# A change to a kernel

A Trainium2 kernel in raw Bass. Each change is traced through the code before it is run; then its result is given, and at the end why.

## The inputs

From the reference program:

~~~python
kernel_name = 'mk_decoder_preln_d1_seqx_r8_6ef2df'
~~~

The reference program's inputs, by name, type and shape:

~~~text
x: float32 [8, 256, 128]
ctx_1024: float32 [8, 1601, 128]
mask_Bx1x1xS2_ff0: float32 [8, 1, 1, 1601]
L0_attn_Wq: float32 [128, 128]
L0_attn_Wk: float32 [128, 128]
L0_attn_Wv: float32 [128, 128]
L0_attn_Wo: float32 [128, 128]
L0_attn_rel_emb: float32 [32, 16]
L0_xattn_cq_w: float32 [128, 128]
L0_xattn_cq_b: float32 [128]
L0_xattn_ck_w: float32 [128, 128]
L0_xattn_ck_b: float32 [128]
L0_xattn_cv_w: float32 [128, 128]
L0_xattn_cv_b: float32 [128]
L0_xattn_co_w: float32 [128, 128]
L0_xattn_co_b: float32 [128]
L0_xattn_co_g: float32 [128]
L0_xattn_co_be: float32 [128]
L0_xattn_sq_w: float32 [128, 128]
L0_xattn_sq_b: float32 [128]
L0_xattn_sk_w: float32 [128, 128]
L0_xattn_sk_b: float32 [128]
L0_xattn_sv_w: float32 [128, 128]
L0_xattn_sv_b: float32 [128]
L0_xattn_so_w: float32 [128, 128]
L0_xattn_so_b: float32 [128]
L0_xattn_so_g: float32 [128]
L0_xattn_so_be: float32 [128]
L0_xattn_fi_w: float32 [128, 512]
L0_xattn_fi_b: float32 [512]
L0_xattn_fo_w: float32 [512, 128]
L0_xattn_fo_b: float32 [128]
L0_xattn_fo_g: float32 [128]
L0_xattn_fo_be: float32 [128]
L0_ffn_w_gate: float32 [128, 8]
L0_ffn_w_gate_up: float32 [8, 128, 1024]
L0_ffn_w_down: float32 [8, 512, 128]
~~~

## The kernel

This version passes the check below. Parts that the changes do not touch are left out, as marked.

~~~python
import numpy as np
import concourse.bass as bass
from concourse import mybir
from contextlib import ExitStack
F32 = mybir.dt.float32
F32R = mybir.dt.float32r
BF16 = mybir.dt.bfloat16
U32 = mybir.dt.uint32
I32 = mybir.dt.int32
ALU = mybir.AluOpType
ACT = mybir.ActivationFunctionType
AX = mybir.AxisListType
B, S, D = 8, 256, 128
H, HD = 16, 8
NCTX = 1601
TOK = B * S
NT = TOK // 128
QT = S // 128
PAIRS = H // 2
HALF, ROW_TERMS, ROW_MASK = 64, 3, 51
SELF_ROWS, CROSS_ROWS = 51, 54
# ... lines 22 to 37 left out
CTX_TILES = (NCTX + 127) // 128
LAST_BATCH = B - 1
MASK_COLS, MASK_REST = divmod(B * NCTX, 128)
# ... lines 41 to 61 left out
class Build:
# ... lines 63 to 67 left out
    def sb(self, name, shape, dt=F32, stack=None):
        self.names += 1
        return (stack or self.stack).enter_context(self.nc.sbuf_tensor(f"{name}_{self.names}", shape, dt))
    def sem(self, name, stack):
# ... lines 72 to 74 left out
        self.sems.append(self.nc.alloc_semaphore(f"{name}_{self.names}"))
        return self.sems[-1]
    def lasting(self, name, stack):
        self.names += 1
        s = self.nc.alloc_semaphore(f"{name}_{self.names}")
# ... lines 80 to 85 left out
def allocate(k):
    nc = k.nc
    k.X = k.sb("X", [128, NT, D])
# ... lines 89 to 107 left out
    k.HALF = k.sb("HALF", [128, NT])
    k.BANK = [k.stack.enter_context(nc.psum_tensor(f"bank{i}", [128, 512], F32)) for i in range(8)]
    k.RING = [bank[:, :] for bank in k.BANK]
    k.PO, k.PX = k.BANK[6], k.BANK[7]
    def dram(name, shape, dt):
        return nc.dram_tensor(name, shape, dt, kind="Internal")
# ... lines 114 to 117 left out
    k.dC = dram("ctx_k_parts", [B, 2, 4 * HD + 3, PAIRS, NCTX], BF16)
# ... lines 119 to 123 left out
    k.dMask = dram("mask_parts", [3, B * NCTX], BF16)
ROW = {n: i for i, n in enumerate(["cv_b", "co_b", "co_g", "co_be", "sv_b", "so_b", "so_g", "so_be",
# ... lines 126 to 130 left out
def zeros(k, shape, ones=False):
    return bass.AP(tensor=k.ins["fills"].tensor, offset=int(ones) * (TOK // 2),
                   ap=[[0, n] for n in shape] + [[1, TOK // 2]])
# ... lines 134 to 143 left out
def load_queries(k, sp, n, c, sem, pairs=slice(0, PAIRS), halves=(0, 1)):
    load_terms(k, sp, k.dQ[n], k.QP, RUNS_Q, c, sem, pairs, halves)
def load_keys(k, sp, n, c, sem, pairs=slice(0, PAIRS), halves=(0, 1)):
    load_terms(k, sp, k.dK[n], k.KP, RUNS_K, c, sem, pairs, halves)
# ... lines 148 to 154 left out
def load_terms(k, sp, dram, rows, runs, c, sem, pairs, halves):
    tokens = slice(512 * c, 512 * (c + 1))
    for s in halves:
        r = HALF * s + ROW_TERMS
# ... lines 159 to 162 left out
def store_terms(sp, dram, parts, c, sem):
    for s in range(2):
        sp.dma_start(dram.ap()[s].rearrange("(a d) p n -> (d p) a n", a=3)[:, :, 512 * c:512 * (c + 1)],
                     parts[HALF * s:HALF * (s + 1), :, 512 * c:512 * (c + 1)]).then_inc(sem, 16)
NTILES = CTX_TILES
def batch_of(g):
    return divmod(g, PAIRS)
def head_sums(k, bank, slot_of, b, kinds=(0, 1)):
# ... lines 171 to 186 left out
def join_and_measure(k, v, g, out, projected, other, sems):
    added, stats, meanvar, eps_added = sems
    nc, four = k.nc, slice(4 * g, 4 * g + 4)
# ... lines 190 to 199 left out
def root(k, pl, g, eps_added, rstd):
    four = slice(4 * g, 4 * g + 4)
    pl.wait_ge(eps_added, g + 1)
    k.nc.gpsimd.tensor_tensor(k.RSTD[:, four], k.RSTD[:, four], k.HALF[:, four], ALU.pow).then_inc(rstd, 1)
class Front:
# ... lines 205 to 208 left out
    def __init__(self, k, st):
# ... lines 210 to 221 left out
        self.REST = k.sb("rest", [H, NREL], stack=st)
# ... lines 223 to 298 left out
    def scalar(self, act):
        k, nc, I = self.k, self.k.nc, self.k.ins
# ... lines 301 to 309 left out
        nc.scalar.copy(self.REST[:, :], k.RING[0][0:H, 0:NREL]).then_inc(self.table_taken, 1)
# ... lines 311 to 345 left out
    def vector(self, v):
        k, nc = self.k, self.k.nc
        nc.vector.memset(self.MASK[:, MASK_COLS:], 0.0).then_inc(self.mask_cleared, 1)
        def measure(g):
            v.wait_ge(self.x_in[g], 16)
            for t in range(4 * g, 4 * g + 4):
                nc.vector.bn_stats(k.STAT[:, t, :], k.X[:, t, :]).then_inc(self.stats, 1)
# ... lines 353 to 358 left out
        def normalise(g):
            v.wait_ge(self.rstd, g + 1)
            for t in range(4 * g, 4 * g + 4):
                nc.vector.tensor_scalar(k.Y[:, t, :], k.X[:, t, :], k.MV[:, t, 0:1], k.RSTD[:, t:t + 1],
# ... lines 363 to 374 left out
        split_parts(v, nc.vector, self.table_split, 0, [self.FPARTS[:, a, 0:NREL] for a in range(3)], self.REST[:, :])
# ... lines 376 to 388 left out
        what, c = self.ITEMS[i]
# ... lines 390 to 393 left out
    def gpsimd(self, pl):
        k, nc = self.k, self.k.nc
        def find_root(g):
            four = slice(4 * g, 4 * g + 4)
            pl.wait_ge(self.eps_added, g + 1)
            nc.gpsimd.tensor_tensor(k.RSTD[:, four], k.RSTD[:, four], k.HALF[:, four], ALU.pow).then_inc(self.rstd, 1)
        nc.gpsimd.memset(self.FPARTS[:, :, NREL:PITCH], 0.0).then_inc(self.pad_set, 1)
        nc.gpsimd.memset(k.HALF[:, :], -0.5).then_inc(self.half_set, 1)
# ... lines 402 to 419 left out
    def wait_for_tables(self, eng, p):
        for n, pairs in enumerate(self.GROUPS):
# ... lines 422 to 428 left out
        what, c = self.ITEMS[i]
# ... lines 430 to 432 left out
    def sync(self, sp, qk_in, sums):
        k, I = self.k, self.k.ins
        x = I["x"].rearrange("b (q p) d -> p (b q) d", p=128)
        for g in range(4):
            sp.dma_start(k.X[:, 4 * g:4 * g + 4, :], x[:, 4 * g:4 * g + 4, :]).then_inc(self.x_in[g], 16)
        sp.dma_start(self.ANTI, I["constants"][:, 128:256]).then_inc(self.anti_in, 16)
        sp.wait_ge(self.mask_cleared, 1)
        rest = 128 * MASK_COLS
        for dst, src in [(self.BROW[0:1, :, :], I["column_b"].unsqueeze(0)), (self.QKW, I["qk_w"].rearrange("w p n -> p w n")),
                         (self.MASK[:, 0:MASK_COLS], bass.AP(tensor=I["mask"].tensor, offset=0,
                                                             ap=[[MASK_COLS, 128], [1, MASK_COLS]])),
                         (self.MASK[0:1, MASK_COLS:], bass.AP(tensor=I["mask"].tensor, offset=rest,
# ... lines 445 to 447 left out
        for s in range(2):
            fill_group(k, sp, k.QP, HALF * s, False, slice(0, 512), self.rows_set)
            fill_group(k, sp, k.KP, HALF * s, True, slice(0, 512), self.rows_set)
        sp.wait_ge(self.table_taken, 1)
        sp.dma_start(k.dF.ap()[:, 0:NREL], self.F).then_inc(self.sums_stored, 16)
        def load_tables(n):
            heads = slice(2 * self.GROUPS[n][0], 2 * self.GROUPS[n][-1] + 2)
# ... lines 455 to 458 left out
        def load_sums(n):
            heads = slice(2 * self.GROUPS[n][0], 2 * self.GROUPS[n][-1] + 2)
# ... lines 461 to 472 left out
        early, late = slice(0, PAIRS // 2), slice(PAIRS // 2, PAIRS)
# ... lines 474 to 487 left out
        for c in range(1, 4):
            for s in range(2):
                tokens = slice(512 * c, 512 * (c + 1))
                fill_group(k, sp, k.QP, HALF * s, False, tokens, self.rows_rest)
                fill_group(k, sp, k.KP, HALF * s, True, tokens, self.rows_rest)
# ... lines 493 to 500 left out
        def place_mask(b):
            for s in range(2):
                src = bass.AP(tensor=flat.tensor, offset=b * NCTX, ap=[[0, PAIRS], [B * NCTX, 3], [1, NCTX]])
# ... lines 504 to 527 left out
class Middle:
# ... lines 529 to 558 left out
            nc.tensor.matmul(k.RING[4 + i % 4], k.WQK[:, WQ["S"] + (what == "k"), :], k.XT[:, 512 * c:512 * (c + 1)],
                             start=True, stop=True).then_inc(self.made, 1)
# ... lines 561 to 633 left out
        what, c = self.ITEMS[i]
# ... lines 635 to 646 left out
    def prepare(self, i):
        k = self.k
        x, row, four = (k.Y, "so_b", slice(4 * i, 4 * i + 4)) if i < 4 else (k.X, "fo_be", slice(4 * i - 16, 4 * i - 12))
# ... lines 650 to 652 left out
        what, c = self.ITEMS[i]
# ... lines 654 to 656 left out
    def sync(self, sp, qk_in, sums):
        k = self.k
        take, spread, give, place = sums
        for s in range(2):
            fill_rows(k, sp, k.QP, HALF * s, False, self.rows_set)
# ... lines 662 to 664 left out
        for pairs, done in ((slice(0, PAIRS // 2), self.first_in), (slice(PAIRS // 2, PAIRS), self.rest_in)):
# ... lines 666 to 685 left out
def phase_self(k, name):
# ... lines 687 to 689 left out
    GRAIN, PM, SCORE = [k.BANK[0], k.BANK[1], k.PX], k.BANK[2], k.BANK[3:6]
# ... lines 691 to 715 left out
    turn = {x: n for n, x in enumerate(turns)}
    def grain_bank(what, n):
        return GRAIN[turn[what, n] % 3]
    with ExitStack() as st:
# ... lines 720 to 730 left out
        MG = k.sb("MG", [128, 3, 2, 2, QT], stack=st)
        MN = k.sb("MN", [128, 3, 2, 2, QT], stack=st)
# ... lines 733 to 775 left out
        def copy_maxima(copy, eng, u, heads, done):
            b, p = batch_of(2 * u)
            eng.wait_ge(m_turned, u + 1)
            for s in heads:
                rows = slice(HALF * s, HALF * s + 3)
                last = copy(k.QP[rows, p:p + 2, b * S:(b + 1) * S],
# ... lines 782 to 784 left out
        def _(pe):
# ... lines 786 to 793 left out
            def half(s):
                return slice(HALF * s, HALF * s + SELF_ROWS)
            def wait_for_grain(u, i):
                b, p = batch_of(2 * u + i // 2)
# ... lines 798 to 807 left out
            def grain_product(u, i, bank, qt):
                b, p = batch_of(2 * u + i // 2)
                a, rows = b * S + 128 * qt, half(1 - i % 2)
                last = nc.tensor.matmul(bank[:, S * qt:S * (qt + 1)], k.QP[rows, p, a:a + 128],
                                        k.KP[rows, p, b * S:(b + 1) * S], start=True, stop=True)
                if qt == QT - 1:
                    last.then_inc(grain_made, 1)
            def grain(u, i):
                if u < 2:
                    bank = wait_for_grain(u, i)
                    for qt in range(QT):
                        grain_product(u, i, bank, qt)
            def scores(u, i):
                n, s = 4 * u + i, i % 2
                b, p = batch_of(2 * u + i // 2)
# ... lines 823 to 827 left out
                for c in range(4 if bias else 0):
                    table = k.U[:, 2 * p + s, 0:S]
                    both = bass.AP(tensor=table.tensor, offset=table.offset + 224 - 32 * c,
                                   ap=[table.ap[0], [-128, QT], [1, S]])
# ... lines 832 to 838 left out
                for t in range(QT):
                    a = b * S + 128 * t
                    last = nc.tensor.matmul(bank[:, S * t:S * (t + 1)], k.KP[half(s), p, a:a + 128],
                                            k.QP[half(s), p, b * S:(b + 1) * S], start=not bias,
                                            stop=(not bias or t == QT - 1), skip_group_check=bias)
                    if t == QT - 1:
                        last.then_inc(s_ready, 1)
                    if u + 2 < UNITS:
                        grain_product(u + 2, i, ahead, t)
            def values(u, i):
# ... lines 849 to 853 left out
                for t in range(QT):
                    for c in range(4):
                        b, p = batch_of(2 * u + c // 2)
                        last = nc.tensor.matmul(k.PO[32 * c:32 * c + HD + 1, 0:S],
                                                k.VPS[:, QT * b + t, 2 * p + c % 2, :],
                                                PT[(4 * u + c) % 8][:, S * t:S * (t + 1)],
                                                start=(t == 0), stop=(t == QT - 1), skip_group_check=True)
                last.then_inc(pv_done, 1)
            def max_rows(u, i):
# ... lines 863 to 870 left out
                for pair in range(2):
                    for s in range(2):
                        for q in range(QT):
                            c = S * pair + 128 * q
                            last = nc.tensor.transpose(out[HALF * s:HALF * s + 3, c:c + 128],
# ... lines 876 to 892 left out
        def _(act):
# ... lines 894 to 912 left out
        def _(v):
            front.vector(v)
            def maxima(u, i):
# ... lines 916 to 931 left out
                if bias:
                    nc.vector.memset(TOUCH[0:1, n % 2:n % 2 + 1], 0.0)
                    for q in range(QT):
                        last = nc.vector.tensor_tensor_reduce(
                            out=JUNK[:, 2 * (n % 2) + q, :], in0=bank[:, S * q:S * (q + 1)],
                            in1=k.UQ[:, 2 * p + s, 128 * q:128 * q + S][:, ::-1], scale=1.0, scalar=-3.0e38,
                            op0=ALU.add, op1=ALU.max, accum_out=MG[:, u % 3, j, s, q:q + 1])
                    last.then_inc(grain_read, 1)
                else:
                    nc.vector.tensor_reduce(MN[:, u % 3, j, s, :], bank[:, :].rearrange("p (q n) -> p q n", q=QT),
                                            AX.X, ALU.max, negate=True).then_inc(grain_read, 1)
            def negate(u, i):
                v.wait_ge(grain_read, 4 * u + 4)
                if u >= 3:
                    v.wait_ge(max_split, 4 * (u - 2))
                nc.vector.tensor_scalar(MN[:, u % 3, :, :, :], MG[:, u % 3, :, :, :], -1.0, None,
                                        ALU.mult).then_inc(neg_ready, 1)
            def reciprocals(b, i):
                v.wait_ge(sums_in, 16 * (b + 1))
                if b > 0:
                    v.wait_ge(rec_out, 16 * b)
                nc.vector.reciprocal(SUMS[:, 1, :], SUMS[:, 0, :]).then_inc(compact_done, 1)
            def scale(b, i):
                v.wait_ge(rec_in, 16 * (b + 1))
                v.wait_ge(sums_turned, b + 1)
                nc.vector.tensor_tensor(k.CAT[:, b * S:(b + 1) * S], grain_bank("c", b)[:, 0:S], REC,
                                        ALU.mult).then_inc(sums_done, 1)
            def divide_last(b, i):
                bank = grain_bank("c", b)
                v.wait_ge(sums_turned, b + 1)
                v.wait_ge(sums_done, b)
                nc.vector.reciprocal(REC, bank[:, S:2 * S]).then_inc(rec_done, 1)
                v.wait_ge(rec_done, 1)
                nc.vector.tensor_tensor(k.CAT[:, b * S:(b + 1) * S], bank[:, 0:S], REC,
                                        ALU.mult).then_inc(sums_done, 1)
            actions = {"g": maxima, "r": reciprocals, "c": scale, "e": divide_last}
            if bias:
                actions["neg"] = negate
            else:
                actions["m"] = lambda u, i: copy_maxima(nc.vector.tensor_copy, v, u, (1,), m_rows_second)
            run(dve_plan, actions)
        @block.gpsimd
        def _(pl):
            front.gpsimd(pl)
            nc.gpsimd.memset(ZERO[:, :], 0.0).then_inc(zero_made, 1)
            pl.wait_ge(zero_made, 1)
            def copy(out, x):
                return nc.gpsimd.tensor_tensor(out, x, ZERO[:, :].broadcast_to(list(x.shape)), ALU.add)
            def split_maxima(u, i):
                if bias:
                    pl.wait_ge(neg_ready, u + 1)
                else:
                    pl.wait_ge(grain_read, 4 * u + 4)
                if u >= 3:
                    pl.wait_ge(m_turned, u - 2)
                x = MN[:, u % 3, :, :, :].rearrange("p j s q -> p (j s q)")
                parts = [MP[:, u % 3, :, a] for a in range(3)]
                copy(parts[0], x).then_inc(max_split, 1)
                pl.wait_ge(max_split, 4 * u + 1)
                nc.gpsimd.tensor_tensor(x, x, parts[0], ALU.subtract).then_inc(max_split, 1)
                pl.wait_ge(max_split, 4 * u + 2)
                copy(parts[1], x).then_inc(max_split, 1)
                pl.wait_ge(max_split, 4 * u + 3)
                nc.gpsimd.tensor_tensor(parts[2], x, parts[1], ALU.subtract).then_inc(max_split, 1)
                if not bias and UNITS // 2 <= u < UNITS // 2 + 8:
                    front.prepare(u - UNITS // 2)
            run(pool_plan, {"split": split_maxima})
# ... lines 999 to 1007 stand in the diff
    plan = []
    for j in range(T):
        t = j + LEAD
        plan.append(("s", t % T, t // T))
        if t % T == T - 2:
            plan.append(("h", T - 1, t // T))
        if j in (5, 10) and rounds:
            plan.append(rounds[j // 10])
        if j == 1 and p < 3:
            plan.append((("e", "r", "c")[p], 0, 0))
        if j in bursts:
            if bursts[j] == 1:
                plan.append(("m", 0, 1))
# ... lines 1021 to 1033 stand in the diff
def cross_steps(actions):
    for step in range(-2, B * PAIRS + 1):
        b, p = divmod(step, PAIRS)
        for what, i, ahead in cross_plan(p):
            if what not in actions:
                continue
            if what in ("T", "K", "V"):
                if 0 <= b < LAST_BATCH:
                    actions[what](b + 1, i)
            elif what in "rc":
                if 0 < b < B:
                    actions[what](b - 1, i)
            elif what == "e":
                if b == B:
                    actions[what](b - 1, i)
            elif 0 <= step + ahead < B * PAIRS:
                actions[what](step + ahead, i)
def cross_ring():
    turns = [(what, 0, i) for what in "TKV" for i in range(4)]
    cross_steps({what: lambda unit, i, what=what: turns.append((what, unit, i)) for what in "smceTKV"})
# ... lines 1054 to 1064 stand in the diff
    GRAIN, RING = k.BANK[0:4], [k.BANK[4], k.BANK[5], k.PX]
    NG = len(GRAIN)
    TURNS = cross_ring()
    turn = {x: n for n, x in enumerate(TURNS)}
    def bank_of(what, unit, i):
        return RING[turn[what, unit, i] % 3]
    fours = [list(range(t, min(t + 4, T))) for t in range(0, T, 4)]
    LOADS = 16 * 2 * 3
    Q_LOADS = 16 * 2 * len(RUNS_Q)
    with ExitStack() as st:
        VP = [k.sb(f"VP{i}", [128, T, H, HD + 1], stack=st) for i in range(2)]
        own = k.sb("PT", [128, NP - 2, 2 * S], stack=st)
        xt = k.XT[:, :].rearrange("p (r n) -> p r n", r=4)
        PT = [own[:, i, :] for i in range(NP - 2)] + [xt[:, 2, :], xt[:, 3, :]]
        KF = xt[:, 0:2, :]
        OT = k.sb("OT", [128, NO, S], stack=st)
        MG = k.sb("MG", [128, 4, 4, 4], stack=st)
        MN = k.sb("MN", [128, 4, 4], stack=st)
        MP = k.sb("MP", [128, 4, 4, 3], BF16, stack=st)
        REC = k.sb("REC", [128, S], stack=st)
        SUMS = k.sb("SUMS", [128, 4, SEGMENT], stack=st)
        ZERO = k.sb("ZERO", [128, 1], stack=st)
        CN = k.sb("CN", [128, T, D], stack=st)
        CT = k.sb("CT", [128, T * 128], stack=st)
        KPARTS = k.sb("KPARTS", [128, 3, N], BF16, stack=st)
        KF0 = OT[:, 0:4, :].rearrange("p (c j) n -> p c (j n)", c=2)
        QF = k.CAT[:, :].rearrange("p (c n) -> p c n", c=4)
        QPARTS = own[:, :, :].bitcast(BF16).rearrange("p r n -> p (r n)").rearrange("p (a n) -> p a n", a=3)
        def sem(n):
            return k.sem(n, st)
        m_ready, m_read = sem("m_ready"), sem("m_read")
        neg_ready, max_split, m_turned, m_rows = sem("neg_ready"), sem("max_split"), sem("m_turned"), sem("m_rows")
        s_ready, exp_done, pv_done = sem("s_ready"), sem("exp_done"), sem("pv_done")
        o_read, sums_turned, rec_done, sums_done = sem("o_read"), sem("sums_turned"), sem("rec_done"), sem("sums_done")
        sums_out, sums_in, sums_added = sem("sums_out"), sem("sums_in"), sem("sums_added")
        compact_done, rec_out, rec_in = sem("compact_done"), sem("rec_out"), sem("rec_in")
        qk_in = [sem(f"qk_in{c}") for c in range(4)]
        vp_set, zero_made, psum_cleared = sem("vp_set"), sem("zero_made"), sem("psum_cleared")
        ctx_in, ctx_turned, ctx_t_taken = sem("ctx_in"), sem("ctx_turned"), sem("ctx_t_taken")
        k_made, k_taken, k_split, k_stored = sem("k_made"), sem("k_taken"), sem("k_split"), sem("k_stored")
        v_made, v_taken = sem("v_made"), sem("v_taken")
        k_first, q_made, q_taken, q_stored = sem("k_first"), sem("q_made"), sem("q_taken"), sem("q_stored")
        q_split = [sem("q_split_first"), sem("q_split_rest")]
        rows_set, late_in, first_half = sem("rows_set"), sem("late_in"), sem("first_half")
        k_rest, projected, added, stats, meanvar = (sem(n) for n in ("k_rest", "projected", "added", "stats", "meanvar"))
        eps_added, rstd, normed, y_turned, x_taken = (sem(n) for n in
                                                      ("eps_added", "rstd", "normed", "y_turned", "x_taken"))
        kp_in = [sem(f"kp_in{p}") for p in range(PAIRS)]
        block = st.enter_context(nc.Block())
        @block.tensor
        def _(pe):
            def take_bank(what, unit, i):
                n = turn[what, unit, i]
                if n >= 3:
                    old, a, j = TURNS[n - 3]
                    if old == "s":
                        pe.wait_ge(exp_done, T * a + j + 1)
                    elif old == "m":
                        pe.wait_ge(m_rows, a + 1)
                    elif old in "ce":
                        pe.wait_ge(sums_done, a + 1)
                    elif old == "T":
                        pe.wait_ge(ctx_t_taken, 4 * a + j + 1)
                    elif old == "K":
                        pe.wait_ge(k_taken, 4 * a + j + 1)
                    else:
                        pe.wait_ge(v_taken, 4 * a + j + 1)
                return RING[n % 3]
# ... lines 1133 to 1140 stand in the diff
                    pe.wait_ge(rows_set, 16 * 12)
                    pe.wait_ge(q_taken, 4)
                if p == 0 and u == 0 and b % 2 == 0:
# ... lines 1144 to 1151 stand in the diff
                    pe.wait_ge(m_rows, g + 1)
                if i == T - 1:
                    pe.wait_ge(first_half, g + 1)
                    tile_product(g, i, 1, bank_of("s", g, i), 1).then_inc(s_ready, 1)
                    return
                bank = take_bank("s", g, i)
                tile_product(g, i - i % 2, i % 2, bank, 0)
                tile_product(g, i - i % 2 + 1, i % 2, bank, 1).then_inc(s_ready, 1)
            def tile_product(g, t, s, bank, at):
                b, p = batch_of(g)
                half = slice(HALF * s, HALF * s + CROSS_ROWS)
                return nc.tensor.matmul(bank[0:rows[t], S * at:S * (at + 1)], k.KP[half, p, 128 * t:128 * t + rows[t]],
                                        k.QP[half, p, b * S:(b + 1) * S], start=True, stop=True)
            def last_tile(g, i):
                tile_product(g, i, 0, take_bank("s", g, i), 0).then_inc(first_half, 1)
            def values(g, i):
                b, p = batch_of(g)
                pe.wait_ge(exp_done, T * g + V_BURSTS[i][-1] + 1)
                if i == 0:
                    if g > 0:
                        pe.wait_ge(o_read, g)
                    if p == 0:
                        pe.wait_ge(v_taken, 4 * (b + 1))
                for t in V_BURSTS[i]:
                    for s in range(2):
                        n, at = (t - t % 2 + s, t % 2) if t < T - 1 else (t, s)
                        spans = [(t % 2, 0, S)] if t < T - 1 else [(0, 0, S // 2), (1, S // 2, S // 2)]
                        for half, q, w in spans:
                            c = 2 * half + s
                            last = nc.tensor.matmul(k.PO[32 * c:32 * c + HD + 1, q:q + w],
                                                    VP[b % 2][0:rows[t], t, 2 * p + s, :],
                                                    PT[(T * g + n) % NP][0:rows[t], S * at + q:S * at + q + w],
                                                    start=(t < 2), stop=(t >= T - 3), skip_group_check=True)
                last.then_inc(pv_done, 1)
            def max_rows(g, i):
                pe.wait_ge(max_split, 4 * (g + 1))
                out = take_bank("m", g, i)[:, :].bitcast(BF16)
                for j in range(4):
                    r = HALF * (j // 2)
                    last = nc.tensor.transpose(out[r:r + 3, 128 * (j % 2):128 * (j % 2 + 1)], MP[:, g % 4, j, :],
                                               k.IDB[:, :])
                last.then_inc(m_turned, 1)
            def batch_values(b, i):
                pe.wait_ge(o_read, PAIRS * (b + 1))
                head_sums(k, take_bank("c", b, i), lambda g: OT[:, g % NO, :], b, (0,)).then_inc(sums_turned, 1)
            def last_values(b, i):
                pe.wait_ge(o_read, PAIRS * (b + 1))
                head_sums(k, take_bank("e", b, i), lambda g: OT[:, g % NO, :], b).then_inc(sums_turned, 1)
            def turn_context(b, i):
                if i == 0:
                    pe.wait_ge(ctx_in, 32 * (b + 1))
                bank = take_bank("T", b, i)
                for j, t in enumerate(fours[i]):
                    m = rows[t]
                    last = nc.tensor.transpose(bank[:, 128 * j:128 * j + m], CN[0:m, t, :], k.ID[0:m, 0:m])
                last.then_inc(ctx_turned, 1)
            def make_keys(b, i):
                if i == 0:
                    pe.wait_ge(ctx_t_taken, 4 * (b + 1))
                bank = take_bank("K", b, i)
                a, w = chunks[i]
                nc.tensor.matmul(bank[:, 0:w], k.WQK[:, WQ["C"] + 1, :], CT[:, a:a + w],
                                 start=True, stop=True).then_inc(k_made, 1)
            def make_values(b, i):
                bank = take_bank("V", b, i)
                for j, t in enumerate(fours[i]):
# ... lines 1218 to 1221 left out
            prepare = {"T": turn_context, "K": make_keys, "V": make_values}
            def project_self(g):
                for j in range(4):
                    t = 4 * g + j
                    last = nc.tensor.matmul(GRAIN[g][:, 128 * j:128 * (j + 1)], k.CAT[:, 128 * t:128 * (t + 1)],
                                            k.WVO[:, 1, :], start=True, stop=True)
                last.then_inc(projected, 1)
            def turn_normed(g):
                pe.wait_ge(added, g + 1)
                pe.wait_ge(normed, 4 * (g + 1))
                for j in range(4):
                    last = nc.tensor.transpose(GRAIN[g][:, 128 * j:128 * (j + 1)], k.Y[:, 4 * g + j, :], k.ID[:, :])
                last.then_inc(y_turned, 1)
            def make_queries(g):
                pe.wait_ge(x_taken, g + 1)
                nc.tensor.matmul(GRAIN[g][:, :], k.WQK[:, WQ["C"], :], k.XT[:, 512 * g:512 * (g + 1)],
# ... lines 1238 to 1260 left out
            cross_steps({"s": scores, "h": last_tile, "g": grain, "v": values, "m": max_rows, "c": batch_values,
                         "e": last_values, "T": turn_context, "K": make_keys, "V": make_values})
        @block.scalar
        def _(act):
            def exponentials(g, t):
                n = T * g + t
                act.wait_ge(s_ready, n + 1)
                if n >= NP:
                    old, tile = divmod(n - NP, T)
                    act.wait_ge(pv_done, NV * old + burst_of[tile] + 1)
                nc.scalar.activation(PT[n % NP][0:rows[t], :], bank_of("s", g, t)[0:rows[t], :],
                                     ACT.Exp).then_inc(exp_done, 1)
            def place_maxima(g, i):
                b, p = batch_of(g)
                act.wait_ge(m_turned, g + 1)
                for s in range(2):
                    half_m = slice(HALF * s, HALF * s + 3)
                    last = nc.scalar.copy(k.QP[half_m, p, b * S:(b + 1) * S],
                                          bank_of("m", g, i)[:, :].bitcast(BF16)[half_m, 0:S])
                last.then_inc(m_rows, 1)
            def read_sums(g, i):
                act.wait_ge(pv_done, NV * (g + 1))
                if g >= NO:
                    act.wait_ge(sums_turned, (g - NO) // PAIRS + 1)
                    act.wait_ge(sums_out, 16 * PAIRS * ((g - NO) // PAIRS + 1))
                nc.scalar.copy(OT[:, g % NO, :], k.PO[:, 0:S]).then_inc(o_read, 1)
            def take_turned(b, i):
                act.wait_ge(ctx_turned, 4 * b + i + 1)
                w = min(512, N - 512 * i)
                nc.scalar.copy(CT[:, 512 * i:512 * i + w], bank_of("T", b, i)[:, 0:w]).then_inc(ctx_t_taken, 1)
            def take_keys(b, i):
                act.wait_ge(k_made, 4 * b + i + 1)
                if b > 1 or i >= 2 and b == 1:
                    act.wait_ge(k_split, 4 * (4 * (b - 1) + i - 1))
                a, w = chunks[i]
                nc.scalar.activation(KF[:, i % 2, 0:w], bank_of("K", b, i)[:, 0:w], ACT.Identity,
                                     bias=k.COLS[:, COL["ck"]:COL["ck"] + 1]).then_inc(k_taken, 1)
            def take_first_keys(i):
                act.wait_ge(k_made, i + 1)
                if i >= 2:
                    act.wait_ge(k_first, 3 * (i - 1))
                a, w = chunks[i]
                for out in (KF0[:, i % 2, 0:w], KPARTS[:, SLOT_K[0], a:a + w]):
                    last = nc.scalar.activation(out, bank_of("K", 0, i)[:, 0:w], ACT.Identity,
                                                bias=k.COLS[:, COL["ck"]:COL["ck"] + 1])
                last.then_inc(k_taken, 1)
            def take_normed(g):
                act.wait_ge(y_turned, g + 1)
                nc.scalar.copy(k.XT[:, 512 * g:512 * (g + 1)], GRAIN[g][:, :]).then_inc(x_taken, 1)
            def take_queries(g):
                act.wait_ge(q_made, g + 1)
                for out in (QF[:, g, :], QPARTS[:, SLOT_Q[0], 512 * g:512 * (g + 1)]):
                    last = nc.scalar.activation(out, GRAIN[g][:, :], ACT.Identity, scale=SCALE,
                                                bias=k.COLS[:, 8 + COL["cq"]:9 + COL["cq"]])
                last.then_inc(q_taken, 1)
            for i in range(4):
                take_turned(0, i)
            take_normed(0)
            take_first_keys(0)
            take_queries(0)
            take_first_keys(1)
            take_normed(1)
            take_queries(1)
            take_first_keys(2)
            take_first_keys(3)
            for g in range(2, 4):
                take_normed(g)
                take_queries(g)
            act.wait_ge(q_stored, 32 * 4)
            act.wait_ge(k_first, 6)
            act.wait_ge(k_rest, 6)
            cross_steps({"s": exponentials, "m": place_maxima, "o": read_sums, "T": take_turned, "K": take_keys})
        @block.vector
        def _(v):
# ... lines 1335 to 1346 stand in the diff
                    v.wait_ge(max_split, 4 * (g - 3))
                nc.vector.tensor_reduce(MN[:, g % 4, :], MG[:, g % 4, :, :], AX.X, ALU.max,
                                        negate=True).then_inc(neg_ready, 1)
            def reciprocals(b, i):
                v.wait_ge(sums_in, 32 * (b + 1))
                nc.vector.tensor_tensor(SUMS[:, 2, :], SUMS[:, 0, :], SUMS[:, 1, :], ALU.add).then_inc(sums_added, 1)
                v.wait_ge(sums_added, b + 1)
                if b > 0:
                    v.wait_ge(rec_out, 16 * b)
                nc.vector.reciprocal(SUMS[:, 3, :], SUMS[:, 2, :]).then_inc(compact_done, 1)
            def scale(b, i):
                v.wait_ge(rec_in, 16 * (b + 1))
                v.wait_ge(sums_turned, b + 1)
                nc.vector.tensor_tensor(k.CAT[:, b * S:(b + 1) * S], bank_of("c", b, i)[:, 0:S], REC[:, :],
                                        ALU.mult).then_inc(sums_done, 1)
            def divide_last(b, i):
                bank = bank_of("e", b, i)
                v.wait_ge(sums_turned, b + 1)
                v.wait_ge(sums_done, b)
                nc.vector.reciprocal(REC[:, :], bank[:, S:2 * S]).then_inc(rec_done, 1)
                v.wait_ge(rec_done, 1)
                nc.vector.tensor_tensor(k.CAT[:, b * S:(b + 1) * S], bank[:, 0:S], REC[:, :],
                                        ALU.mult).then_inc(sums_done, 1)
            def take_values(b, i):
                bank = bank_of("V", b, i)
                v.wait_ge(v_made, 4 * b + i + 1)
                if i == 0 and b >= 2:
                    v.wait_ge(pv_done, NV * PAIRS * (b - 1))
                for j, t in enumerate(fours[i]):
                    m = rows[t]
                    last = nc.vector.tensor_tensor(VP[b % 2][0:m, t, :, 0:HD],
                                                   bank[0:m, 128 * j:128 * (j + 1)].rearrange("p (h d) -> p h d", h=H),
                                                   k.ROWS[0:m, ROW["cv_b"], :].rearrange("p (h d) -> p h d", h=H),
                                                   ALU.add)
                last.then_inc(v_taken, 1)
            def measure(g):
                v.wait_ge(projected, g + 1)
                join_and_measure(k, v, g, k.X, GRAIN[g][:, :], k.X, (added, stats, meanvar, eps_added))
            def normalise(g):
                v.wait_ge(rstd, g + 1)
                for t in range(4 * g, 4 * g + 4):
                    nc.vector.tensor_scalar(k.Y[:, t, :], k.X[:, t, :], k.MV[:, t, 0:1], k.RSTD[:, t:t + 1],
                                            ALU.subtract, ALU.mult).then_inc(normed, 1)
            def split_queries(g):
                v.wait_ge(q_taken, g + 1)
                split_lower(v, nc.vector, q_split[0], 3 * g,
                            [QPARTS[:, a, 512 * g:512 * (g + 1)] for a in SLOT_Q], QF[:, g, :])
            def split_first_keys(i):
                a, w = chunks[i]
                v.wait_ge(k_taken, i + 1)
                split_lower(v, nc.vector, k_first, 3 * i, [KPARTS[:, j, a:a + w] for j in SLOT_K], KF0[:, i % 2, 0:w])
            measure(0)
            measure(1)
            normalise(0)
            measure(2)
            normalise(1)
            split_queries(0)
            split_first_keys(0)
            measure(3)
            split_first_keys(1)
            normalise(2)
            split_queries(1)
            normalise(3)
# ... lines 1410 to 1415 left out
        def _(pl):
            nc.gpsimd.memset(ZERO[:, :], 0.0).then_inc(zero_made, 1)
            pl.wait_ge(zero_made, 1)
            def copy(out, x):
                return nc.gpsimd.tensor_tensor(out, x, ZERO[:, :].broadcast_to(list(x.shape)), ALU.add)
# ... lines 1421 to 1432 left out
            def split_keys(b, i):
# ... lines 1434 to 1436 left out
                a, w = chunks[i]
# ... lines 1438 to 1446 left out
            def split_first_keys(i):
                a, w = chunks[i]
# ... lines 1449 to 1468 left out
            for g in range(4):
                four = slice(4 * g, 4 * g + 4)
# ... lines 1471 to 1473 left out
        def _(sp):
            ctx = k.ins["ctx"].rearrange("b n d -> (b n) d")
            dC = k.dC.ap()
            full = NCTX // 128
            def load_context(b):
                sp.dma_start(CN[:, 0:full, :], ctx[bass.ds(b * NCTX, full * 128), :]
                             .rearrange("(t p) d -> p t d", p=128)).then_inc(ctx_in, 16)
                sp.dma_start(CN[0:rows[full], full, :],
                             ctx[bass.ds(b * NCTX + full * 128, rows[full]), :]).then_inc(ctx_in, 16)
            def store_parts(b):
# ... lines 1484 to 1488 left out
                for s in range(2):
                    half = slice(HALF * s, HALF * (s + 1))
                    sp.dma_start(dC[b, s, HD:4 * HD, :, :].rearrange("(a d) p n -> (d p) a n", a=3),
                                 KPARTS[half, :, :]).then_inc(k_stored, 16)
                    sp.dma_start(dC[b, s, 0:HD, :, :].rearrange("d p n -> (d p) n"),
                                 KPARTS[half, SLOT_K[0], :]).then_inc(k_stored, 16)
                sp.wait_ge(k_stored, 64 * (b + 1))
            def load_keys(b, p):
                for s in range(2):
                    r = HALF * s + ROW_TERMS
                    sp.dma_start(k.KP[r:r + 4 * HD, p, 0:N], dC[b, s, 0:4 * HD, p, :]).then_inc(kp_in[p], 16)
                    sp.dma_start(k.KP[r + 4 * HD:r + 6 * HD, p, 0:N],
                                 dC[b, s, 2 * HD:4 * HD, p, :]).then_inc(kp_in[p], 16)
                    sp.dma_start(k.KP[r + 6 * HD:r + 6 * HD + 3, p, 0:N],
# ... lines 1503 to 1505 left out
            def take_sums(g):
                b, p = batch_of(g)
# ... lines 1508 to 1511 left out
            def spread_sums(b):
# ... lines 1513 to 1515 left out
                for half in range(2):
                    src = bass.AP(tensor=k.dHalves.ap().tensor, offset=2 * S * half,
                                  ap=[[4 * S, PAIRS], [SEGMENT, 2 * S // SEGMENT], [1, SEGMENT]])
                    sp.dma_start(SUMS[:, half, :], src).then_inc(sums_in, 16)
# ... lines 1520 to 1536 left out
            for s in range(2):
                m, mask = HALF * s, HALF * s + ROW_MASK
                fill_rows(k, sp, k.QP, m, False, rows_set)
                fill_rows(k, sp, k.QP, mask, True, rows_set)
# ... lines 1541 to 1559 left out
            for b in range(LAST_BATCH):
# ... lines 1561 to 1566 left out
                for p in range(PAIRS):
                    sp.wait_ge(s_ready, T * (PAIRS * b + p + 1))
# ... lines 1569 to 1575 left out
def phase_tail(k):
    nc = k.nc
    with ExitStack() as st:
# ... lines 1579 to 1588 left out
        NG = NT // 4
        JOIN, TURNED, WIDE = k.RING[0:2], k.RING[2], k.RING[3:5]
        block = st.enter_context(nc.Block())
        @block.sync
        def _(sp):
# ... lines 1594 to 1602 left out
        def _(pe):
# ... lines 1604 to 1618 left out
            def widen(g):
                pe.wait_ge(taken, g + 1)
                for f in range(FT):
# ... lines 1622 to 1624 left out
                    nc.tensor.matmul(WIDE[i % 2], k.FI[:, 128 * f:128 * (f + 1)], k.XT[:, 512 * g:512 * (g + 1)],
                                     start=True, stop=True).then_inc(wide_made, 1)
            def narrow(g):
                pe.wait_ge(added, NG + g - 1)
# ... lines 1629 to 1635 left out
            def gate(g):
                pe.wait_ge(last_normed, g + 1)
                pe.wait_ge(taken, NG)
# ... lines 1639 to 1669 left out
        def _(act):
# ... lines 1671 to 1673 left out
            def take_wide(g):
                if g >= 2:
                    act.wait_ge(projected, NG + g - 1)
                for f in range(FT):
                    i = FT * g + f
                    act.wait_ge(wide_made, i + 1)
                    nc.scalar.activation(GE[:, g % 2, f, :], WIDE[i % 2], ACT.Gelu,
# ... lines 1681 to 1709 left out
        def _(v):
            def measure(n, g, x):
# ... lines 1712 to 1717 left out
                four = slice(4 * g, 4 * g + 4)
                nc.vector.tensor_scalar(k.RSTD[:, four], k.MV[:, four, 1], EPS, None, ALU.add).then_inc(eps_added, 1)
            def join(i, n, g, residual):
                four = slice(4 * g, 4 * g + 4)
# ... lines 1722 to 1738 left out
            def normalise_last(n, g):
                v.wait_ge(rstd, n + 1)
                for t in range(4 * g, 4 * g + 4):
                    last = nc.vector.tensor_scalar(k.Y[:, t, :], k.X[:, t, :], k.MV[:, t, 0:1], k.RSTD[:, t:t + 1],
                                                   ALU.subtract, ALU.mult)
                last.then_inc(last_normed, 1)
            for g in range(NG):
                join(g, g, g, k.Y)
                normalise(g, g, g, "so_g", k.Y, lambda t: k.ROWS[:, ROW["so_be"], :], normed)
            for g in range(NG):
                n = NG + 2 * g
                v.wait_ge(biased, g + 1)
                join(NG + g, n, g, RES)
                if g >= 1:
                    normalise_last(n - 1, g - 1)
                normalise(NG + g, n, g, "fo_g", k.X, lambda t: k.X[:, t, :], summed)
                v.wait_ge(summed, g + 1)
                measure(n + 1, g, k.X)
            normalise_last(3 * NG - 1, NG - 1)
        @block.gpsimd
        def _(pl):
            def find_root(n, g):
                four = slice(4 * g, 4 * g + 4)
                pl.wait_ge(eps_added, n + 1)
                nc.gpsimd.tensor_tensor(k.RSTD[:, four], k.RSTD[:, four], k.HALF[:, four], ALU.pow).then_inc(rstd, 1)
            def add_bias(g):
                four = slice(4 * g, 4 * g + 4)
# ... lines 1766 to 1769 left out
            for g in range(NG):
# ... lines 1771 to 1773 left out
            for g in range(NG):
                for n in (NG + 2 * g, NG + 2 * g + 1):
# ... lines 1776 to 1800 left out
def low_part(k, pl, i):
    e, j = divmod(i, 3)
    raw, high = weight_piece(k, e, j, 0)
    _, out = weight_piece(k, e, j, 1)
    pl.wait_ge(k.w_high, i + 1)
    k.nc.gpsimd.tensor_tensor(out, raw, high, ALU.subtract).then_inc(k.w_low, 1)
def phase_experts(k):
    nc = k.nc
    with ExitStack() as st:
# ... lines 1810 to 1880 left out
        def _(sp):
# ... lines 1882 to 1885 left out
            for c, (t0, t1) in enumerate(ENDS_AT):
                sp.dma_start(YF[:, t0:t1, :, :], rows[:, t0:t1, :, :]).then_inc(y_in[c], 16)
            out = k.out.rearrange("b (q p) d -> p (b q) d", p=128)
            for c, (t0, t1) in enumerate(ENDS_AT):
                sp.wait_ge(added, c + 1)
                sp.dma_start(out[:, t0:t1, :], k.X[:, t0:t1, :]).then_inc(out_done, 16)
            sp.wait_ge(out_done, 16 * len(ENDS_AT))
        @block.tensor
        def _(pe):
# ... lines 1895 to 1916 left out
            def up(j, e):
                pe.wait_ge(x_low, j + 1)
                for bank, free, n0, made in ((G_BANK, silu_done, 0, g_made), (U_BANK, ac_done, FF, u_made)):
                    if j >= 2:
                        pe.wait_ge(free, j - 1)
                    for n, (a, b) in enumerate(((0, 0), (0, 1), (1, 0))):
# ... lines 1923 to 1962 left out
        def _(act):
# ... lines 1964 to 1968 left out
            for c in range(2):
                half = slice(NT * c, NT * (c + 1))
                nc.scalar.activation(VALUES[:, half, 1, :], IN_TILE[:, half, :], ACT.Copy,
# ... lines 1972 to 2000 left out
        def _(v):
# ... lines 2002 to 2009 left out
            then(V.tensor_reduce(MX[:, :], lg, AX.X, ALU.max))
# ... lines 2011 to 2016 left out
            then(V.tensor_reduce(DEN[:, :], LG[:, :, :], AX.X, ALU.add))
# ... lines 2018 to 2036 left out
            then(V.tensor_reduce(TILES[:, :], OVER[:, :, :], AX.X, ALU.add))
            then(V.tensor_tensor(BEFORE[:, :, :], TILES[:, :].unsqueeze(1).broadcast_to([128, E, E]),
                                 BELOW[:, :, :], ALU.mult))
            then(V.tensor_reduce(FIRST[:, :], BEFORE[:, :, :], AX.X, ALU.add))
# ... lines 2041 to 2044 left out
            then(V.tensor_reduce(POS[:, :].rearrange("p (c t) -> p c t", c=2), PLACES[:, :, :, :], AX.X, ALU.add))
# ... lines 2046 to 2062 left out
            then(V.tensor_reduce(OWNER[:, :], PAST[:, :, :], AX.X, ALU.add))
            V.tensor_copy(OWNERI[:, :], OWNER[:, :]).then_inc(owners, 1)
            v.wait_ge(listed, 1)
            then(V.tensor_reduce(CODE[:, :], X_BANK[:, 0:2 * NS].rearrange("p (v s) -> p s v", v=2), AX.X, ALU.add))
# ... lines 2067 to 2090 left out
            def take(j):
# ... lines 2092 to 2094 left out
                V.tensor_reduce(YR[:, j % YRS, :], Y_BANK[j % 2][:, 0:2 * D].rearrange("p (a d) -> p d a", a=2),
                                AX.X, ALU.add).then_inc(y_taken, 1)
# ... lines 2097 to 2106 left out
            for c, (t0, t1) in enumerate(ENDS_AT):
                v.wait_ge(y_in[c], 16)
                for t in range(t0, t1):
                    V.scalar_tensor_tensor(out=k.X[:, t, :], in0=YF[:, t, 0, :], scalar=GATES[:, t, 0:1],
                                           in1=k.X[:, t, :], op0=ALU.mult, op1=ALU.add).then_inc(first_added, 1)
                v.wait_ge(second, t1)
                v.wait_ge(first_added, t1)
                V.tensor_tensor(k.X[:, t0:t1, :], k.X[:, t0:t1, :], YF[:, t0:t1, 1, :], ALU.add).then_inc(added, 1)
        @block.gpsimd
        def _(pl):
# ... lines 2117 to 2150 left out
def program(nc, ins, out):
    k = Build(nc, ins, out)
    with k.stack:
        allocate(k)
        with ExitStack() as st:
            k.KP = k.sb("KP", [128, PAIRS, TOK], BF16, stack=st)
            k.QP = k.sb("QP", [128, PAIRS, TOK], BF16, stack=st)
# ... lines 2158 to 2187 left out
def kernel(**inputs):
# ... lines 2189 to 2195 left out
    for name, a in data.items():
        arrays[f"in_{name}"] = a
        ins[name] = nc.dram_tensor(f"in_{name}", a.shape, _mybir.dt.from_np(a.dtype), kind="ExternalInput").ap()
# ... lines 2199 to 2202 left out
~~~

## The check

Each version is built for the chip and then run in the instruction-level simulator with its race detector on. The run must end, and the outputs must be finite and agree with the reference within bounds. A version can fail by a data race, a semaphore race, a deadlock, NaN or inf, wrong values, a read of memory that it has not written, or a refusal by the build. The simulator fills memory that was never written with NaN and refuses most reads of bytes that still belong to an earlier tile.

## Change 1, to the kernel above

~~~diff
--- before.py
+++ after.py
@@ -999,9 +999,11 @@
         @block.sync
         def _(sp):
             front.sync(sp, qk_in, (take_sums, spread_sums, give_reciprocals, place_reciprocals))
+WIDE = 512
+GRAINS = 4 * (NCTX // WIDE) + 1
 V_BURSTS = (range(0, 4), range(4, 8), range(8, NTILES))
 def cross_plan(p):
-    T, G, LEAD = NTILES, 16, 3
+    T, G, LEAD = NTILES, GRAINS, 3
     what, i = ("T", "T", "K", "K", "V", "V", None, None)[p], 2 * (p % 2)
     rounds = [(what, i, 0), (what, i + 1, 0)] if what else []
     bursts = {tiles[-1]: i for i, tiles in enumerate(V_BURSTS)}
@@ -1021,13 +1023,13 @@
             plan.append(("v", bursts[j], 0))
         plan += [("g", g, 2) for g in range(G * (j + 1) // T if j else 0, min(G, G * (j + 2) // T))]
     return plan + [("o", 0, 0), ("neg", 0, 2), ("split", 0, 2)]
-def grain_order(chunks):
-    rest = [[(s, qt, u, a, w) for qt in range(QT) for u, (a, w) in enumerate(chunks)] for s in range(2)]
+def grain_order():
+    rest = [[(s, qt, u) for qt in range(QT) for u in range(NCTX // WIDE)] for s in range(2)]
     order, half = [], 0
     for what, i, _ in cross_plan(PAIRS - 1):
         if what == "s":
             half = 1 - i % 2 if i < NTILES - 1 else 0
-        if what == "g":
+        if what == "g" and i < GRAINS - 1:
             order.append((rest[half] or rest[1 - half]).pop(0))
             half = 1 - half
     return order
@@ -1054,11 +1056,13 @@
     return turns
 def phase_cross(k):
     nc = k.nc
-    T, N, G = NTILES, NCTX, 16
+    T, N, G = NTILES, NCTX, GRAINS
     rows = [min(128, N - 128 * t) for t in range(T)]
     CW = (NCTX + 3) // 4
     chunks = [(c * CW, min(CW, N - c * CW)) for c in range(4)]
-    grains = grain_order(chunks)
+    grains = grain_order()
+    EDGE = WIDE * (N // WIDE)
+    REST = N - EDGE
     NV = len(V_BURSTS)
     burst_of = {t: i for i, tiles in enumerate(V_BURSTS) for t in tiles}
     NP, NO = 8, 10
@@ -1133,8 +1137,6 @@
             def grain(g, u):
                 n = G * g + u
                 b, p = batch_of(g)
-                s, qt, _, a, w = grains[u]
-                half = slice(HALF * s, HALF * s + CROSS_ROWS)
                 if n >= NG:
                     pe.wait_ge(m_read, n - NG + 1)
                 if n == 0:
@@ -1144,8 +1146,20 @@
                     pe.wait_ge(qk_in[b // 2], Q_LOADS)
                 if u == 0:
                     pe.wait_ge(kp_in[p], LOADS * (b + 1))
-                nc.tensor.matmul(GRAIN[n % NG][:, 0:w], k.QP[half, p, b * S + 128 * qt:b * S + 128 * (qt + 1)],
-                                 k.KP[half, p, a:a + w], start=True, stop=True).then_inc(m_ready, 1)
+                if u < G - 1:
+                    s, qt, chunk = grains[u]
+                    grain_product(g, s, qt, GRAIN[n % NG][:, :], WIDE * chunk).then_inc(m_ready, 1)
+                    return
+                for qt in range(QT):
+                    for s in range(2):
+                        at = REST * (2 * s + qt)
+                        last = grain_product(g, s, qt, GRAIN[n % NG][:, at:at + REST], EDGE)
+                last.then_inc(m_ready, 1)
+            def grain_product(g, s, qt, out, a):
+                b, p = batch_of(g)
+                half = slice(HALF * s, HALF * s + CROSS_ROWS)
+                return nc.tensor.matmul(out, k.QP[half, p, b * S + 128 * qt:b * S + 128 * (qt + 1)],
+                                        k.KP[half, p, a:a + out.shape[1]], start=True, stop=True)
             def scores(g, i):
                 b, p = batch_of(g)
                 if i == 0:
@@ -1335,12 +1349,16 @@
             nc.vector.memset(k.PO[:, :], 0.0).then_inc(psum_cleared, 1)
             def maxima(g, u):
                 n = G * g + u
-                s, qt, chunk, a, w = grains[u]
                 if u == 0 and g >= 4:
                     v.wait_ge(neg_ready, g - 3)
                 v.wait_ge(m_ready, n + 1)
-                nc.vector.tensor_reduce(MG[:, g % 4, 2 * s + qt, chunk:chunk + 1], GRAIN[n % NG][:, 0:w],
-                                        AX.X, ALU.max).then_inc(m_read, 1)
+                if u < G - 1:
+                    s, qt, chunk = grains[u]
+                    out, x = MG[:, g % 4, 2 * s + qt, chunk:chunk + 1], GRAIN[n % NG][:, :]
+                else:
+                    out = MG[:, g % 4, :, N // WIDE]
+                    x = GRAIN[n % NG][:, 0:4 * REST].rearrange("p (j n) -> p j n", j=4)
+                nc.vector.tensor_reduce(out, x, AX.X, ALU.max).then_inc(m_read, 1)
             def negate(g, i):
                 v.wait_ge(m_read, G * (g + 1))
                 if g >= 4:
~~~

### Trace

1. Hunks in order.
- Hunk 1 adds module names `WIDE = 512` and `GRAINS = 4 * (NCTX // WIDE) + 1`. `cross_plan` takes `G` from `GRAINS` instead of 16.
- Hunk 2: `grain_order()` lists (s, qt, chunk) over three whole chunks and skips grain index `GRAINS - 1`.
- Hunk 3: `phase_cross` sets `G = GRAINS`, `EDGE` and `REST`. `chunks` stays for the key projection.
- Hunks 4 and 5: tensor `grain`. Twelve grains of 512 columns fill one bank of `GRAIN` (BANK 0 to 3) each. The last grain puts four products of `REST` columns in one bank. The semaphore is `m_ready`, and `grain_product` is new.
- Hunk 6: vector `maxima`. Grains 0 to 11 reduce a whole bank to one column of `MG`; grain 12 reduces [128, 4, REST] to four entries. The semaphore is `m_read`.

2. Constants. NCTX = 1601, so NCTX // 512 = 3, GRAINS = 13, EDGE = 1536 and REST = 65. NTILES = 1728 // 128 = 13. The edge bank holds 4 * 65 = 260 fp32 columns, or 1040 bytes of 2048. The wide grains use exactly 512 columns, the limit for one matmul output.

3. Does the plan issue every grain once? The range is `range(G * (j + 1) // T if j else 0, min(G, G * (j + 2) // T))` with G = T = 13. At j = 0 it gives 0 and 1; at j = 1 it gives 2; at j = 6 it gives 7; at j = 11 it gives 12; at j = 12 it is range(13, 13), which is empty. That is 13 grains in ascending order, with "neg" and "split" after them.

4. `grain_order`: each `rest[s]` has 2 * 3 = 6 entries, 12 in all. The guard `i < GRAINS - 1` makes 12 pops, and `rest[half] or rest[1 - half]` falls back when one list is empty. `grains[0..11]` is complete, and u = 12 never indexes it. This closes.

5. Names. `phase_tail` assigns `JOIN, TURNED, WIDE = ...`, so that name is local there and hides the global. `GRAINS` is read only after the module body has run.

6. Coverage of the keys. The wide chunks start at 0, 512 and 1024 and end at 1536. The edge covers 1536 to 1600, since `a + out.shape[1]` = 1536 + 65 = 1601. Keys are loaded into `k.KP[..., p, 0:N]` with N = 1601, so nothing past the loaded columns is read. The `kp_in[p]` wait at u = 0 precedes all thirteen grains on the tensor queue.

7. Do the maxima land in the right slots? The matmul uses `at = REST * (2 * s + qt)`. The reader views columns 0:260 as (j n) with j = 4, so j = 2s + qt, and writes `MG[:, g % 4, :, N // WIDE]`, column 3. The wide grains write columns 0 to 2 of row 2s + qt. All 16 entries per `g % 4` are written before `negate` reduces them. `MG` is [128, 4, 4, 4], so index 3 is in range. Input and output of the reduction are [128, 4, 65] and [128, 4]. The vector engine has one PSUM input here and an fp32 SBUF output, which is legal.

8. Semaphore counts. One `m_ready` and one `m_read` arrive per grain. Edge grain g = 0 has n = 12 and bank 12 % 4 = 0; `pe.wait_ge(m_read, 9)` means grain 8, the previous user of BANK 0, has been read. `maxima` waits `m_ready` at 13. `negate` waits `m_read` at 13 * (g + 1). For g = 5, n = 65 to 77, and the edge uses bank 1 after `m_read` 74. Rewriting `MG` at g >= 4 waits `neg_ready` at g - 3, which covers g - 4. Counts are consistent and no cycle appears: from the fifth on, each grain needs from the vector queue only the read four grains back.

9. Accumulation flags in the edge bank. All four products have start=True and stop=True at disjoint columns. Each later start clears written-bits of the bank but not data, and nothing accumulates afterwards. The reduction therefore finds finished values, provided the writes themselves do not clash.

10. Do those writes clash? The loop `for qt in range(QT): for s in range(2):` issues (qt, s) = (0,0), (0,1), (1,0), (1,1) with no wait between them. In `grain_product`, `half = slice(HALF * s, HALF * s + CROSS_ROWS)`, so s = 0 contracts over partitions 0 to 53 and s = 1 over 64 to 117. The row position in the array follows the operands' start partition: row 0 in a 64-row tile for s = 0, row 64 for s = 1. These are different row tiles. All four outputs take 128 partitions of one bank, so all four quadrants are shared.

11. Does queue order save it? The Trainium skill's tensor engine page says matmuls in distinct row groups run concurrently, starting about 4 ns apart, and end in program order. Ordered ends do not stop overlapping writes. Its PSUM page says different row tiles may not access the same bank at the same time, that software must synchronise them, and that such writes into one bank and quadrant raised the collision error at four or more fp32 columns per matmul. Here each matmul writes 65 columns. Disjoint columns do not help, because the page keeps accesses apart by bank and quadrant rather than by address.

12. Does any wait order the pair? Between product (0,0) and (0,1) there is none; only `last.then_inc(m_ready, 1)` after the fourth increments anything. By contrast, the score path keeps both products of an ordinary bank on one half, `i % 2`. For the last key tile, whose bank holds both halves, `last_tile` increments `first_half`, and `scores` does `pe.wait_ge(first_half, g + 1)` before the second half's product. The edge grain has no counterpart to that wait.

13. Do neighbouring grains have the same trouble? Wide grains alternate halves but each uses its own bank, and a bank is reused only after `m_read`. Score tiles use BANK 4, 5 and PX, so they share no bank with `GRAIN`. The fault is confined to the edge grain, and it recurs at all three boundaries inside it: (0,0)/(0,1), (0,1)/(1,0), (1,0)/(1,1).

14. Other places: `MN`, `MP` and the rows for the maxima keep their counts. The left-out sync lines around the key reload are not shown; the shown wait on `s_ready` for a pair follows that pair's grains, because scores follow `m_rows`. Nothing else is found.

15. Weighing. Indices, coverage, counts and shapes all close. The unordered writes from two row tiles into one bank occur at the first edge grain, g = 0, u = 12, in step -2, before any score. The same pattern occurs on every schedule and comes before any value could be compared. The forecast is a PSUM bank conflict between two unordered matmuls.

Verdict before the run: it fails with a data race (chance of passing: 8 in 100).

### Result

The version failed with a data race.

~~~text
PsumBankConflict: PSUM bank conflict (core 0): PE WRITE(bank0) and the earlier PE WRITE(bank0) both use PSUM bank 0, partitions 0-31, and nothing orders them: the earlier instruction is PE instruction #1704 and engine PE is only synchronized with PE instructions through #1700. PSUM collision: two Tensor Engine matmuls from different row tiles (stationary operands at SBUF partitions 0 and 64, tiling mode 64x128) write the same PSUM bank quadrant (partitions 0-127 and 0-127) without ordering. The PE array runs different row tiles of one tiling mode concurrently; on trn2 this is NRT error 1004 (PSUM_COLLISION) at 4 or more fp32 columns per matmul and silently wrong sums at 1-2 columns.
Prior Instruction I-4466 :  PE Matmult wait:S[m_read_129]>=9 out=[dt.float32@bank0_set:[[512, 128], [1, 65]]] in=[dt.bfloat16@KP_17_set+1536:[[16384, 54], [1, 65]], dt.bfloat16@QP_18_set:[[16384, 54], [1, 128]]] start_tensor_calc=True stop_tensor_calc=True tile_size=(64, 128) tile_position=(0, 0) 
Current Instruction I-4467 :  PE Matmult out=[dt.float32@bank0_set+130:[[512, 128], [1, 65]]] in=[dt.bfloat16@KP_17_set+1050112:[[16384, 54], [1, 65]], dt.bfloat16@QP_18_set+1048576:[[16384, 54], [1, 128]]] start_tensor_calc=True stop_tensor_calc=True tile_size=(64, 128) tile_position=(64, 0) 
~~~

## Trying a fix

Steps 10 to 13 found this. Instruction I-4466 is (qt, s) = (0, 0) at column 0 of bank0, row tile (0, 0). I-4467 is (0, 1) at column 130, row tile (64, 0). Only the wait `m_read` >= 9 precedes them, so the halves need a wait between them.

~~~diff
--- before.py
+++ after.py
@@ -1111,4 +1111,5 @@
         q_split = [sem("q_split_first"), sem("q_split_rest")]
         rows_set, late_in, first_half = sem("rows_set"), sem("late_in"), sem("first_half")
+        edge_half = sem("edge_half")
         k_rest, projected, added, stats, meanvar = (sem(n) for n in ("k_rest", "projected", "added", "stats", "meanvar"))
         eps_added, rstd, normed, y_turned, x_taken = (sem(n) for n in
@@ -1151,6 +1152,9 @@
                     grain_product(g, s, qt, GRAIN[n % NG][:, :], WIDE * chunk).then_inc(m_ready, 1)
                     return
-                for qt in range(QT):
-                    for s in range(2):
+                for s in range(2):
+                    if s == 1:
+                        last.then_inc(edge_half, 1)
+                        pe.wait_ge(edge_half, g + 1)
+                    for qt in range(QT):
                         at = REST * (2 * s + qt)
                         last = grain_product(g, s, qt, GRAIN[n % NG][:, at:at + REST], EDGE)
~~~

Both products of half 0 now precede those of half 1, and one wait per grain replaces three mixed boundaries. The increment sits on the second product of half 0, and matmuls complete in order. Columns and `m_ready` counts stay. `edge_half` reaches 64, one per pair, and its wait depends only on matmuls already issued, so it adds no cycle. The risks are one more semaphore, whose total is not printed, and a later fault that the first stop hid. Chance of passing: 88 in 100.

The patched version passed the check.

The run confirms that ordering half 0 before half 1 clears the conflict; the patched version was not run on a chip. The patch cures the fault and gives up overlap of the two halves inside the edge grain. "Only the wait `m_read` >= 9 precedes them" is too strong: earlier waits such as `kp_in` at `u == 0` precede them too. No other printed place needs mending.

## Why change 1 failed

The rule, from the Trainium skill's PSUM page and the message, is that matmuls from different row tiles of one tiling mode may not write one bank quadrant unordered. Before the change each grain was a single matmul with a bank to itself until `m_read`, so no bank of `GRAIN` held grain products of both halves at once. The fault would be real on a chip: that page reports error 1004 at four or more fp32 columns, and each product has 65.

The trace in hindsight. The forecast was right. Steps 10 to 12 decided it, and step 12 rightly contrasts the protected score path, whose wait on `first_half` is the pattern that the patched version follows.

Step 13 is false in "Wide grains alternate halves": `half` is reset at every "s", so by `cross_plan(PAIRS - 1)` the order is 0,1,1,0,1,0,1,0,1,0,0,1. Grains 1 and 2 both take half 1, and grains 9 and 10 both take half 0. The conclusion stands, since each wide grain has its own bank until `m_read`.

Step 14's remark on the key reload rests partly on left-out lines. The patched version keeps thirteen grains and the packed edge bank, and its pass shows no other fault under the check.

To carry over. When several small matmuls of one tiling mode are packed into one PSUM bank and their outputs share a 32-partition quadrant, check that their operands start in the same row tile or that a wait or an explicit drain separates the tiles; disjoint output columns and queue order do not separate them.
